# A change to a kernel

A Trainium2 kernel in raw Bass. Each change is traced through the code before it is run; then its result is given, and at the end why.

## The inputs

From the reference program:

~~~python
kernel_name = 'mk_adaln_d1_jaxref_r8_7e6d00'
_drawn_inputs = setup_inputs
def setup_inputs(seed: int=0):
    np.random.seed(seed)
    _w = jnp.asarray
    def _L0_attn_setup():
        import jax, jax.numpy as jnp
        import numpy as np
        B, S, D = (8, 256, 128)
        EPS = 1e-07
        def _loc_weights(steps):
            idx = jnp.arange(steps)
            location = jnp.abs(idx[None, :] - idx[:, None]).astype(jnp.float32)
            lw = 1.0 / (location + EPS) * (location != 0).astype(jnp.float32)
            return lw
        key = jax.random.key(seed)
        kx, kw = jax.random.split(key)
        x = jax.random.normal(kx, (B, S, D), dtype=jnp.float32)
        limit = float(np.sqrt(6.0 / (D + D)))
        W = jax.random.uniform(kw, (D, D), dtype=jnp.float32, minval=-limit, maxval=limit)
        b = jnp.zeros((D,), dtype=jnp.float32)
        return {'x': x, 'W': W, 'b': b}
    _L0_attn_in = _L0_attn_setup()
    def _L0_ffn_setup():
        import jax, jax.numpy as jnp
        import numpy as np
        D_MODEL, D_FF, N_EXPERTS, TOP_K = (128, 512, 8, 2)
        BATCH, SEQ = (2, 256)
        key = jax.random.key(seed)
        ks = jax.random.split(key, 10)
        s = 0.02
        return {'x': jax.random.normal(ks[0], (BATCH, SEQ, D_MODEL), jnp.float32), 'Wg': jax.random.normal(ks[1], (D_MODEL, N_EXPERTS), jnp.float32) * s, 'W1': jax.random.normal(ks[2], (N_EXPERTS, D_MODEL, D_FF), jnp.float32) * s, 'b1': jnp.zeros((N_EXPERTS, D_FF), jnp.float32), 'W2': jax.random.normal(ks[3], (N_EXPERTS, D_FF, D_MODEL), jnp.float32) * s, 'b2': jnp.zeros((N_EXPERTS, D_MODEL), jnp.float32), 'Ws1': jax.random.normal(ks[4], (D_MODEL, D_FF), jnp.float32) * s, 'bs1': jnp.zeros((D_FF,), jnp.float32), 'Ws2': jax.random.normal(ks[5], (D_FF, D_MODEL), jnp.float32) * s, 'bs2': jnp.zeros((D_MODEL,), jnp.float32)}
    _L0_ffn_in = _L0_ffn_setup()
    _L0_c = _w((lambda *s: np.random.randn(*s).astype(np.float32) * 0.05)(8, 128))
    _L0_wmod = _w((lambda *s: np.random.randn(*s).astype(np.float32) * 0.05)(128, 6 * 128) * 128 ** (-0.5))
    _d = {'L0_attn_x': _L0_attn_in['x'], 'L0_attn_W': _L0_attn_in['W'], 'L0_attn_b': _L0_attn_in['b'], 'L0_ffn_Wg': _L0_ffn_in['Wg'], 'L0_ffn_W1': _L0_ffn_in['W1'], 'L0_ffn_b1': _L0_ffn_in['b1'], 'L0_ffn_W2': _L0_ffn_in['W2'], 'L0_ffn_b2': _L0_ffn_in['b2'], 'L0_ffn_Ws1': _L0_ffn_in['Ws1'], 'L0_ffn_bs1': _L0_ffn_in['bs1'], 'L0_ffn_Ws2': _L0_ffn_in['Ws2'], 'L0_ffn_bs2': _L0_ffn_in['bs2'], 'L0_c': _L0_c, 'L0_wmod': _L0_wmod}
    _x0 = _d['L0_attn_x']
    _d['L0_attn_x'] = jax.random.normal(jax.random.fold_in(jax.random.key(seed), 1), (8, 1024, 128), dtype=_x0.dtype)
    del _x0
    return _d
def setup_inputs(seed=0):
    import zlib
    import numpy as np
    out = dict(_drawn_inputs(seed))
    spreads = {'L0_attn_b': (0.0, 0.8),
     'L0_ffn_b1': (0.0, 0.8),
     'L0_ffn_b2': (0.0, 0.462),
     'L0_ffn_bs1': (0.0, 0.8),
     'L0_ffn_bs2': (0.0, 0.336)}
    factors = {'L0_attn_W': 8.0,
     'L0_ffn_Wg': 2.872,
     'L0_ffn_W1': 5.207,
     'L0_ffn_W2': 4.073,
     'L0_ffn_Ws1': 3.706,
     'L0_ffn_Ws2': 2.849}
    for name, (base, spread) in spreads.items():
        noise = np.random.default_rng([zlib.crc32(name.encode()), seed]).standard_normal(out[name].shape)
        drawn = base * np.exp(spread * noise) if base else spread * noise
        out[name] = jnp.asarray(drawn.astype(out[name].dtype))
    for name, factor in factors.items():
        out[name] = (out[name] * factor).astype(out[name].dtype)
    return out
~~~

## The kernel

This version passes the check below. Parts that the changes do not touch are left out, as marked.

~~~python
from contextlib import ExitStack
import numpy as np
import concourse.bass as bass
from concourse import mybir
F32 = mybir.dt.float32
I32 = mybir.dt.int32
U32 = mybir.dt.uint32
ALU = mybir.AluOpType
ACT = mybir.ActivationFunctionType
AX = mybir.AxisListType
P = 128
B, S, D = 8, 1024, 128
G = S // P
T = B * S
E, F = 8, 512
C = F // P
TILE = 512
K = TILE // P
REGION = T + TILE
ROW = D + 2
ROW_TILES = 2 * T // TILE + E - 1
SPARE = E * REGION
X_ROWS = SPARE + TILE
Z_ROWS = 2 * T
NOWHERE = 2 * Z_ROWS
W2_AT, B1_AT, B2_AT = F, F + C * D, F + C * D + C
PACK = B2_AT + D
MOD = 6 * D
EPS_ATT = 1e-7
EPS_LN = 1e-5
SHARED_TILES = T // TILE
FRONT = 8
RING = 3
assert ROW_TILES % RING == 0
class Chain:
    def __init__(self, eng, sem, start):
        self.eng, self.sem, self.start, self.n = eng, sem, start, 0
    def __call__(self, ins, wait=True):
        ins.then_inc(self.sem, 1)
        self.n += 1
        if wait:
            self.eng.wait_ge(self.sem, self.now())
    def now(self):
        return self.start + self.n
def adaln_moe(nc, x, c_t, wmod, w_att, b_att, wg, packs, out):
    with ExitStack() as ctx:
        def sb(name, shape, dt=F32):
            return ctx.enter_context(nc.sbuf_tensor(name, shape, dt))
        def ps(name, shape):
            return ctx.enter_context(nc.psum_tensor(name, shape, F32))
        def sem(name):
            return ctx.enter_context(nc.semaphore(name))
        rows_x = nc.dram_tensor("rows_x", [X_ROWS, ROW], F32).ap()
        rows_z = nc.dram_tensor("rows_z", [Z_ROWS, D], F32).ap()
        ident = sb("ident", [P, P])
        offdiag = sb("offdiag", [P, P])
        before = sb("before", [P, P])
# ... lines 58 to 106 left out
        chosen = sb("chosen", [P, G, E])
        earlier = sb("earlier", [P, G + 1, E])
        carry = sb("carry", [P, E])
        place = sb("place", [P, G, E])
        slot_f = sb("slot_f", [P, 2, G])
# ... lines 112 to 140 left out
        def value_at(s):
            return value[:, s // 3, (s % 3) * (D + 1):(s % 3) * (D + 1) + D]
# ... lines 143 to 176 left out
        value_step = sem("value_step")
        value_used = sem("value_used")
        att_step = sem("att_step")
        rden_ready = sem("rden_ready")
# ... lines 181 to 185 left out
        ln2_mod_step = sem("ln2_mod_step")
        ln2_h = sem("ln2_h")
        second_rows = sem("second_rows")
        h2t_ps_ready = sem("h2t_ps_ready")
        h2t_staged = sem("h2t_staged")
        h2t_kept = sem("h2t_kept")
        logits_ps_ready = sem("logits_ps_ready")
        logits_ready = sem("logits_ready")
        route_step = sem("route_step")
        chosen_ready = sem("chosen_ready")
        gap_ready = sem("gap_ready")
        gap_exp = sem("gap_exp")
        rank_ps_ready = sem("rank_ps_ready")
        rank_used = sem("rank_used")
        slots_ready = sem("slots_ready")
        scattered = sem("scattered")
        total_ps_ready = sem("total_ps_ready")
        table_step = sem("table_step")
        table_ready = sem("table_ready")
        padded = sem("padded")
        x_loaded = [sem(f"x_loaded{i}") for i in range(RING)]
        w_loaded = [sem(f"w_loaded{i}") for i in range(RING)]
        xt_ps_ready = sem("xt_ps_ready")
        xt_ready = sem("xt_ready")
        up_ready = sem("up_ready")
        hidden_ready = sem("hidden_ready")
        down_ready = sem("down_ready")
        y_evac = sem("y_evac")
        y_step = sem("y_step")
        y_ready = sem("y_ready")
        y_sent = [sem(f"y_sent{i}") for i in range(RING)]
        z_loaded = [sem(f"z_loaded{i}") for i in range(2)]
        fin_step = sem("fin_step")
        fin_ready = sem("fin_ready")
        front_loaded = sem("front_loaded")
        front_step = sem("front_step")
        front_stored = sem("front_stored")
        stored = sem("stored")
        x_v = x.rearrange("(b p g) d -> p b (g d)", b=B, p=P, g=G)
        out_v = out.rearrange("(b p g) d -> b p (g d)", b=B, p=P, g=G)
        z_v = rows_z.rearrange("(k b p g) d -> k b p (g d)", k=2, b=B, p=P, g=G)
        ROUTE, CHOOSE = 26, 13
        z_half = [[hidden[2][:, 2 * i + k, :] for k in range(2)] for i in range(2)]
        z_front = [xhat[:, :, :], xhat2[:, :, :]]
        block = ctx.enter_context(nc.Block())
        def wait(eng, on, count):
            if not isinstance(count, int) or count > 0:
                eng.wait_ge(on, count)
        def exists(b):
            return not isinstance(b, int) or 0 <= b < B
        def batches(eng, batch):
            batch(0, 0)
            batch(1, 1)
            with eng.Fori(1, B // 2 - 1) as i:
                for par in range(2):
                    batch(2 * i + par, par)
            batch(B - 2, 0)
            batch(B - 1, 1)
        def wait_alone(eng, *waits):
            for on, v in waits:
                if not isinstance(v, int) or v > 0:
                    eng.wait_ge(on, v)
                    eng.sem_inc(places_passed, 1)
        @block.sync
        def _(sp):
# ... lines 251 to 263 left out
            def load_tile(j, i, par, first):
                if not first:
                    wait_alone(sp, (y_sent[par], 16 * K * i), (y_evac, FRONT + j - RING + 1))
                e = sp.value_load(table_e[0:1, bass.ds(j, 1)], min_val=0, max_val=E - 1)
                r = sp.value_load(table_r[0:1, bass.ds(j, 1)], min_val=0, max_val=SPARE)
                sp.dma_start(tile_x[par][:, :, :].rearrange("p k r -> p (k r)"),
                             rows_x[bass.ds(r, TILE), :].rearrange("(p k) r -> p (k r)", p=P)).then_inc(x_loaded[par], 16)
                sp.dma_start(w_exp[par][:, :], packs[bass.ds(e, 1), :, :].rearrange("e p n -> (e p) n")).then_inc(w_loaded[par], 16)
# ... lines 272 to 278 left out
            def load_results(b, half):
                for k in range(2):
                    sp.dma_start(z_half[half][k], z_v[k, bass.ds(b, 1), :, half * TILE:(half + 1) * TILE]
                                 .rearrange("b p n -> (b p) n")).then_inc(z_loaded[half], 16)
            def store(b, half):
                sp.wait_ge(fin_ready, 2 * b + half + 1 - FRONT)
                sp.dma_start(out_v[bass.ds(b, 1), :, half * TILE:(half + 1) * TILE].rearrange("b p n -> (b p) n"),
                             res[:, bass.ds(b * G + K * half, K), :].rearrange("p g d -> p (g d)")).then_inc(stored, 16)
# ... lines 287 to 296 left out
        def _(pool):
            step = Chain(pool, const_step, 0)
            nc.gpsimd.iota(lw_mask[:, :].rearrange("p (g q) -> p g q", q=P), pattern=[[1, 2 * G - 1], [G, P]],
                           base=-(G - 1), channel_multiplier=-G, allow_small_or_imprecise_dtypes=True).then_inc(distance_ready, 1)
# ... lines 301 to 312 left out
            step(nc.gpsimd.memset(h_ones[:, :, :, D:D + 1], 1.0), wait=False)
            step(nc.gpsimd.memset(carry[:, :], 0.0), wait=False)
            step(nc.gpsimd.memset(earlier[:, 0, :], 0.0), wait=False)
            step(nc.gpsimd.iota(expert_no[:, :, :], pattern=[[0, G], [1, E]], base=0, channel_multiplier=0,
                                allow_small_or_imprecise_dtypes=True), wait=False)
# ... lines 318 to 323 left out
            step(nc.gpsimd.iota(pad_rows[:, :, D:D + 1].bitcast(I32), pattern=[[0, K]], base=NOWHERE, channel_multiplier=0))
            nc.gpsimd.tensor_copy(carry[0:1, :], region_at[0:1, :]).then_inc(const_ready, 1)
            def rstd_1(b0, b1):
                pool.wait_ge(ln1_moments, b1)
                step = Chain(pool, ln1_pool_step, b0)
                rs = rstd[:, b0 * G:b1 * G]
                nc.gpsimd.tensor_scalar(rs, moments[:, b0 * G:b1 * G, 1], EPS_LN, None, ALU.add).then_inc(ln1_pool_step, b1 - b0)
                pool.wait_ge(ln1_pool_step, b1)
                nc.gpsimd.tensor_tensor(rs, rs, minus_half[:, 0:(b1 - b0) * G], ALU.pow).then_inc(ln1_rstd, b1 - b0)
            def modulation(b0, b1, start):
                pool.wait_ge(mod_evac, 2 * b1)
                step = Chain(pool, mod_step, start)
                for at in (0, 3):
                    shift_, scale, gate = (mod[:, b0:b1, at + i, :] for i in range(3))
                    sz = half_sign[:, b0:b1, :]
                    step(nc.gpsimd.tensor_scalar(scale, scale, 1.0, None, ALU.add), wait=False)
                    step(nc.gpsimd.tensor_scalar(sz, gate, 0.0, -0.5, ALU.is_ge, ALU.add))
                    step(nc.gpsimd.tensor_tensor(gate, gate, sz, ALU.mult))
                    step(nc.gpsimd.tensor_scalar(gate, gate, 0.125, 4.0, ALU.max, ALU.mult))
                    step(nc.gpsimd.tensor_tensor(gate, gate, sz, ALU.mult))
                    if at == 0:
                        step(nc.gpsimd.tensor_tensor(scale, scale, gate, ALU.mult), wait=False)
                        step(nc.gpsimd.tensor_tensor(shift_, shift_, gate, ALU.mult))
                return start + step.n
            def gate_rows(b, par):
                pool.wait_ge(ln1_xhat, b + 1)
                wait(pool, value_step, G * (b - 1))
                h = h_ones[:, par, :, 0:D]
                scale = mod[:, bass.ds(b, 1), 1, :].to_broadcast([P, G, D])
                shift_ = mod[:, bass.ds(b, 1), 0, :].to_broadcast([P, G, D])
                nc.gpsimd.tensor_tensor(h, xhat[:, :, :], scale, ALU.mult).then_inc(gate_step, 1)
                pool.wait_ge(gate_step, b + 1)
                nc.gpsimd.tensor_tensor(h, h, shift_, ALU.add).then_inc(gated, 1)
            def rstd_2(b):
                wait_alone(pool, (ln2_moments, b + 1))
                nc.gpsimd.tensor_scalar(rstd2[:, :], moments2[:, :, 1], EPS_LN, None, ALU.add).then_inc(ln2_pool_step, 1)
                pool.wait_ge(ln2_pool_step, b + 1)
                nc.gpsimd.tensor_tensor(rstd2[:, :], rstd2[:, :], minus_half[:, 0:G], ALU.pow).then_inc(ln2_rstd, 1)
            def expert_rows(b):
                pool.wait_ge(ln2_xhat, b + 1)
                pool.wait_ge(h2t_ps_ready, 2 * b + 2)
                wait(pool, scattered, 16 * 2 * G * b)
                wait(pool, second_rows, b)
                scale = mod[:, bass.ds(b, 1), 4, :].to_broadcast([P, G, D])
                shift_ = mod[:, bass.ds(b, 1), 3, :].to_broadcast([P, G, D])
                nc.gpsimd.tensor_tensor(xhat2[:, :, :], xhat2[:, :, :], scale, ALU.mult).then_inc(ln2_mod_step, 1)
                pool.wait_ge(ln2_mod_step, b + 1)
                nc.gpsimd.tensor_tensor(row_1[:, :, 0:D], xhat2[:, :, :], shift_, ALU.add).then_inc(ln2_h, 1)
            def scatter(b):
                wait_alone(pool, (slots_ready, b + 1))
                for k, rows in enumerate((row_1, row_2)):
                    if k == 1:
                        wait_alone(pool, (second_rows, b + 1))
                    for g in range(G):
                        nc.gpsimd.indirect_dma_start(rows_x[:, :], bass.IndirectOffsetOnAxis(ap=slot[:, k, g:g + 1], axis=0),
                                                     rows[:, g, :], None).then_inc(scattered, 16)
            def batch(b, par):
                if exists(b + 1):
                    gate_rows(b + 1, 1 - par)
                if exists(b - 2):
                    expert_rows(b - 2)
                if exists(b - 1):
                    rstd_2(b - 1)
                if exists(b - 2):
                    scatter(b - 2)
            rstd_1(0, 1)
            done = modulation(0, 1, 0)
            rstd_1(1, 2)
            gate_rows(0, 0)
            done = modulation(1, B, done)
            rstd_1(2, B)
            batches(pool, batch)
            expert_rows(B - 2)
            rstd_2(B - 1)
            scatter(B - 2)
            expert_rows(B - 1)
            scatter(B - 1)
            def send(j, par):
                wait_alone(pool, (y_ready, j + 1))
                for k in range(K):
                    nc.gpsimd.indirect_dma_start(rows_z[:, :], bass.IndirectOffsetOnAxis(ap=tile_x[par][:, k, D:D + 1].bitcast(I32), axis=0),
                                                 tile_y[par][:, k, :], None, bounds_check=Z_ROWS - 1, oob_is_err=False).then_inc(y_sent[par], 16)
            with pool.Fori(0, ROW_TILES // RING) as i:
                for par in range(RING):
                    send(RING * i + par, par)
# ... lines 409 to 411 left out
            with pool.Fori(0, FRONT // 2) as b:
# ... lines 413 to 415 left out
                pool.wait_ge(front_loaded, 32 * (b + 1))
                step = Chain(pool, front_step, 3 * b)
                gate = mod[:, bass.ds(b, 1), 5, :].to_broadcast([P, G, D])
                r = res[:, bass.ds(b * G, G), :]
# ... lines 420 to 427 left out
        def _(act):
# ... lines 429 to 434 left out
            nc.scalar.activation(silu[:, :], c_sb[:, :], ACT.Exp, scale=-1.0).then_inc(silu_exp, 1)
            def modulation(n0, n1):
                for n in range(n0, n1):
                    act.wait_ge(mod_ps_ready, n + 1)
                    nc.scalar.activation(mod[:, n // 2, 3 * (n % 2):3 * (n % 2) + 3, :].rearrange("p m d -> p (m d)"),
                                         score[:, n % 4, 0:MOD // 2], ACT.Copy).then_inc(mod_evac, 1)
            def normalise(b):
                act.wait_ge(ln1_ready, b + 1)
                wait(act, ht_ps_ready, 2 * b)
                wait_alone(act, (gated, b))
                for g in range(G):
                    at = b * G + g
                    ins = nc.scalar.activation(xhat[:, g, :], res[:, bass.ds(at, 1), :].rearrange("p o d -> p (o d)"), ACT.Identity,
                                               scale=rstd[:, bass.ds(at, 1)], bias=shift[:, bass.ds(at, 1)])
                ins.then_inc(ln1_xhat, 1)
            def transposed(b, par, half):
                wait_alone(act, (ht_ps_ready, 2 * b + half + 1))
                nc.scalar.activation(h_t[par][:, half * 512:half * 512 + 512], misc[:, :], ACT.Identity,
                                     scale=mod_col[:, 2, bass.ds(b, 1)], bias=mod_col[:, 0, bass.ds(b, 1)]).then_inc(ht_ready, 1)
            def queries(b, par, half):
                act.wait_ge(qt_ps_ready, 2 * b + half + 1)
                nc.scalar.activation(q_t[par][:, half * 512:half * 512 + 512], misc[:, :], ACT.Identity,
                                     bias=batt_sb[:, 0:1]).then_inc(qt_ready, 1)
            def weights(b, t):
                act.wait_ge(score_used, G * b + t + 1)
                nc.scalar.activation(prob[:, t % 4, :], prob[:, t % 4, :], ACT.Tanh).then_inc(tanh_done, 1)
                act.wait_ge(tanh_done, G * b + t + 1)
                nc.scalar.activation(prob[:, t % 4, :], prob[:, t % 4, :], ACT.Exp).then_inc(exp_done, 1)
            def second_copy(b):
                act.wait_ge(ln2_h, b + 1)
                nc.scalar.activation(row_2[:, :, 0:D], row_1[:, :, 0:D], ACT.Copy).then_inc(second_rows, 1)
            def stage_h2t(b, half):
                wait(act, logits_ps_ready, b)
                wait(act, h2t_kept, b)
                wait_alone(act, (h2t_ps_ready, 2 * b + half + 1))
                nc.scalar.activation(h2_ts[:, half * 512:half * 512 + 512], misc[:, :], ACT.Identity,
                                     scale=mod_col[:, 3, bass.ds(b, 1)], bias=mod_col[:, 1, bass.ds(b, 1)]).then_inc(h2t_staged, 1)
            def keep_h2t(b):
                wait_alone(act, (h2t_staged, 2 * b + 2))
                nc.scalar.activation(h2_t[:, bass.ds(b * S, S)], h2_ts[:, :], ACT.Copy).then_inc(h2t_kept, 1)
            def gap_exponent(b):
                act.wait_ge(gap_ready, b + 1)
                nc.scalar.activation(gap_e[:, :], gap[:, :], ACT.Exp).then_inc(gap_exp, 1)
            def batch(b, par):
                weights(b, 0)
                if exists(b - 2):
                    keep_h2t(b - 2)
                if exists(b + 1):
                    normalise(b + 1)
                weights(b, 1)
                if exists(b - 2):
                    gap_exponent(b - 2)
                weights(b, 2)
                weights(b, 3)
                if exists(b + 1):
                    transposed(b + 1, 1 - par, 0)
                weights(b, 4)
                if exists(b + 1):
                    transposed(b + 1, 1 - par, 1)
                if exists(b - 2):
                    second_copy(b - 2)
                weights(b, 5)
                if exists(b + 1):
                    queries(b + 1, 1 - par, 0)
                weights(b, 6)
                if exists(b + 1):
                    queries(b + 1, 1 - par, 1)
                if exists(b - 1):
                    stage_h2t(b - 1, 0)
                weights(b, 7)
                if exists(b - 1):
                    stage_h2t(b - 1, 1)
            modulation(0, 2)
            act.wait_ge(col_ready, 1)
            normalise(0)
            modulation(2, 2 * B)
            for half in range(2):
                transposed(0, 0, half)
            act.wait_ge(small_loaded, 48)
            for half in range(2):
                queries(0, 0, half)
            batches(act, batch)
            def relu(n, w, par):
                for c in range(C):
                    act.wait_ge(up_ready, C * n + c + 1)
                    nc.scalar.activation(hidden[par][:, c, :], score[:, c, :], ACT.Relu,
                                         bias=w[:, B1_AT + c:B1_AT + c + 1]).then_inc(hidden_ready, 1)
            keep_h2t(B - 2)
            gap_exponent(B - 2)
            act.wait_ge(value_step, G * B)
            act.wait_ge(shared_loaded, 16)
            relu(0, w_shared, 0)
            second_copy(B - 2)
            relu(1, w_shared, 1)
            stage_h2t(B - 1, 0)
            relu(2, w_shared, 0)
            stage_h2t(B - 1, 1)
            keep_h2t(B - 1)
            relu(3, w_shared, 1)
            gap_exponent(B - 1)
            for n in range(4, FRONT - 1):
                relu(n, w_shared, n % 2)
            second_copy(B - 1)
            relu(FRONT - 1, w_shared, 1)
            def expert(j, par):
                act.wait_ge(xt_ps_ready, j + 1)
                act.wait_ge(up_ready, C * (FRONT + j))
                nc.scalar.activation(tile_xt, xt_ps, ACT.Copy).then_inc(xt_ready, 1)
                relu(FRONT + j, w_exp[par], par)
# ... lines 544 to 550 left out
        def _(dve):
            lw_chain = Chain(dve, lw_step, 0)
            dve.wait_ge(distance_ready, 1)
            lw_chain(nc.vector.scalar_tensor_tensor(out=lw[:, :], in0=lw_mask[:, :], scalar=-1.0, in1=lw_mask[:, :], op0=ALU.mult, op1=ALU.max))
            step = Chain(dve, silu_step, 0)
            dve.wait_ge(silu_exp, 1)
            step(nc.vector.tensor_scalar(silu[:, :], silu[:, :], 1.0, None, ALU.add))
            step(nc.vector.reciprocal(silu[:, :], silu[:, :]))
            step(nc.vector.tensor_tensor(silu[:, :], silu[:, :], c_sb[:, :], ALU.mult))
            nc.vector.tensor_copy(silu_b[:, :, :], silu[:, :].rearrange("p (b o) -> p b o", o=1).to_broadcast([P, B, P])).then_inc(silu_ready, 1)
            def moments_of(b, st, mom, chain, done, rows):
                step = Chain(dve, chain, b)
                wait_alone(dve, rows, (done, b))
                for g in range(G):
                    ins = nc.vector.bn_stats(st[:, g, :], res[:, bass.ds(b * G + g, 1), :].rearrange("p o d -> p (o d)"))
                step(ins, wait=False)
                wait_alone(dve, (step.sem, step.now()))
                for g in range(G):
                    ins = nc.vector.bn_aggr(mom[:, g, :], st[:, g, :])
                ins.then_inc(done, 1)
            def moments_1(b):
                moments_of(b, stats, moments[:, b * G:(b + 1) * G, :], ln1_step, ln1_moments,
                           (x_in[min(b, 2)], 16 * (1 if b < 2 else B - 2)))
            def shift_1(b0, b1):
                dve.wait_ge(ln1_rstd, b1)
                nc.vector.scalar_tensor_tensor(out=shift[:, b0 * G:b1 * G], in0=moments[:, b0 * G:b1 * G, 0], scalar=-1.0,
                                               in1=rstd[:, b0 * G:b1 * G], op0=ALU.mult, op1=ALU.mult).then_inc(ln1_ready, b1 - b0)
            def moments_2(b):
                moments_of(b, stats2, moments2, ln2_step, ln2_moments, (value_used, b + 1))
            moments_1(0)
            dve.wait_ge(col_ps_ready, 1)
# ... lines 582 to 591 left out
            def normalise_2(b):
                dve.wait_ge(ln2_rstd, b + 1)
                wait(dve, ln2_h, b)
                for g in range(G):
                    ins = nc.vector.tensor_scalar(xhat2[:, g, :], res[:, bass.ds(b * G + g, 1), :].rearrange("p o d -> p (o d)"),
                                                  moments2[:, g, 0:1], rstd2[:, g:g + 1], ALU.subtract, ALU.mult)
                ins.then_inc(ln2_xhat, 1)
            def weigh(b, t):
                dve.wait_ge(score_ready, G * b + t + 1)
                wait(dve, value_step, G * b + t - 3)
                at = (G - 1 - t) * P
                nc.vector.tensor_tensor(prob[:, t % 4, :].rearrange("p (h n) -> p h n", h=2), score[:, 2 * (t % 2):2 * (t % 2) + 2, :],
                                        lw[:, at:at + S].rearrange("p (h n) -> p h n", h=2), ALU.mult).then_inc(score_used, 1)
            def clear_diagonal(b, t):
                dve.wait_ge(exp_done, G * b + t + 1)
                own = prob[:, t % 4, t * P:(t + 1) * P]
                nc.vector.tensor_tensor(own, own, offdiag[:, :], ALU.mult).then_inc(prob_ready, 1)
            def attend(b):
                dve.wait_ge(value_step, G * b + G)
                step = Chain(dve, att_step, b)
                for i in range(3):
                    n = min(3, G - 3 * i)
                    col = value[:, i, 0:n * (D + 1)].rearrange("p (s d) -> p s d", d=D + 1)[:, :, D]
                    ins = nc.vector.tensor_scalar(den[:, 3 * i:3 * i + n], col, EPS_ATT, None, ALU.add)
                step(ins)
                nc.vector.reciprocal(rden[:, :], den[:, :]).then_inc(rden_ready, 1)
                dve.wait_ge(rden_ready, b + 1)
                for s in range(G):
                    r = res[:, bass.ds(b * G + s, 1), :].rearrange("p o d -> p (o d)")
                    ins = nc.vector.scalar_tensor_tensor(out=r, in0=value_at(s), scalar=rden[:, s:s + 1], in1=r, op0=ALU.mult, op1=ALU.add)
                ins.then_inc(value_used, 1)
            def choose(b):
                dve.wait_ge(logits_ps_ready, b + 1)
                step = Chain(dve, route_step, ROUTE * b)
                nc.vector.tensor_copy(logits[:, :, :].rearrange("p g e -> p (g e)"), misc[:, 0:G * E]).then_inc(logits_ready, 1)
                wait_alone(dve, (logits_ready, b + 1))
                for g in range(G):
                    ins = nc.vector.max(top_v[:, g, :], logits[:, g, :])
                step(ins, wait=False)
                wait_alone(dve, (step.sem, step.now()))
                for g in range(G):
                    ins = nc.vector.max_index(top_i[:, g, :], top_v[:, g, :], logits[:, g, :])
                step(ins, wait=False)
                nc.vector.tensor_tensor(gap[:, :], top_v[:, :, 1], top_v[:, :, 0], ALU.subtract).then_inc(gap_ready, 1)
                dve.wait_ge(route_step, ROUTE * b + step.n)
                step(nc.vector.tensor_copy(top_f[:, :, :], top_i[:, :, :]))
                step(nc.vector.tensor_tensor(hot_1[:, :, :], expert_no[:, :, :], top_f[:, :, 0:1].to_broadcast([P, G, E]), ALU.is_equal), wait=False)
                step(nc.vector.tensor_tensor(hot_2[:, :, :], expert_no[:, :, :], top_f[:, :, 1:2].to_broadcast([P, G, E]), ALU.is_equal))
                step(nc.vector.tensor_tensor(chosen[:, :, :], hot_1[:, :, :], hot_2[:, :, :], ALU.add))
                wait(dve, rank_ps_ready, b)
                for g in range(G):
                    ins = nc.vector.tensor_tensor(earlier[:, g + 1, :], earlier[:, g, :], chosen[:, g, :], ALU.add)
                    if g < G - 1:
                        step(ins)
                ins.then_inc(chosen_ready, 1)
                assert step.n == CHOOSE, step.n
            def assign(b):
                step = Chain(dve, route_step, ROUTE * b + CHOOSE)
                dve.wait_ge(rank_ps_ready, b + 1)
                rank = misc[:, 0:E].rearrange("p (o e) -> p o e", o=1).to_broadcast([P, G, E])
                nc.vector.tensor_tensor(place[:, :, :], earlier[:, 0:G, :], rank, ALU.add).then_inc(rank_used, 1)
                step(nc.vector.tensor_tensor(carry[:, :], carry[:, :], earlier[:, G, :], ALU.add), wait=False)
                dve.wait_ge(rank_used, b + 1)
                step(nc.vector.tensor_tensor(hot_1[:, :, :], hot_1[:, :, :], place[:, :, :], ALU.mult), wait=False)
                step(nc.vector.tensor_tensor(hot_2[:, :, :], hot_2[:, :, :], place[:, :, :], ALU.mult))
                step(nc.vector.tensor_reduce(slot_f[:, 0, :], hot_1[:, :, :], AX.X, ALU.add), wait=False)
                step(nc.vector.tensor_reduce(slot_f[:, 1, :], hot_2[:, :, :], AX.X, ALU.add))
                dve.wait_ge(gap_exp, b + 1)
                step(nc.vector.tensor_scalar(gap_1[:, :], gap_e[:, :], 1.0, None, ALU.add))
                step(nc.vector.reciprocal(w_first[:, :], gap_1[:, :]))
                step(nc.vector.tensor_tensor(w_second[:, :], w_first[:, :], gap_e[:, :], ALU.mult))
                dve.wait_ge(ln2_h, b + 1)
                step(nc.vector.tensor_copy(slot[:, :, :], slot_f[:, :, :]), wait=False)
                step(nc.vector.tensor_copy(row_1[:, :, D + 1], w_first[:, :]), wait=False)
                step(nc.vector.tensor_copy(row_2[:, :, D + 1], w_second[:, :]), wait=False)
                step(nc.vector.tensor_copy(row_1[:, :, D].bitcast(I32), token_no[:, :]), wait=False)
                step(nc.vector.tensor_scalar(row_2[:, :, D].bitcast(I32), token_no[:, :], float(T), None, ALU.add))
                nc.vector.tensor_scalar(token_no[:, :], token_no[:, :], float(S), None, ALU.add).then_inc(slots_ready, 1)
                dve.wait_ge(slots_ready, b + 1)
                assert CHOOSE + step.n == ROUTE, step.n
            ahead = moments_1
            def batch(b, par):
                weigh(b, 0)
                if exists(b - 1):
                    clear_diagonal(b - 1, G - 1)
                if exists(b - 2):
                    choose(b - 2)
                if isinstance(b, int) and b == 0:
                    ahead(2)
                weigh(b, 1)
                clear_diagonal(b, 0)
                if exists(b - 1):
                    attend(b - 1)
                if isinstance(b, int) and b == 0:
                    ahead(3)
                weigh(b, 2)
                clear_diagonal(b, 1)
                if exists(b - 1):
                    moments_2(b - 1)
                if isinstance(b, int) and b == 0:
                    ahead(4)
                weigh(b, 3)
                clear_diagonal(b, 2)
                if exists(b - 2):
                    assign(b - 2)
                weigh(b, 4)
                clear_diagonal(b, 3)
                if exists(b - 1):
                    normalise_2(b - 1)
                if isinstance(b, int) and b == 0:
                    ahead(5)
                for t in range(5, G):
                    weigh(b, t)
                    clear_diagonal(b, t - 1)
                    if isinstance(b, int) and b == 0 and t < G - 1:
                        ahead(t + 1)
                if isinstance(b, int) and b == 0:
                    shift_1(2, B)
            batches(dve, batch)
            clear_diagonal(B - 1, G - 1)
            choose(B - 2)
            attend(B - 1)
            moments_2(B - 1)
            assign(B - 2)
            normalise_2(B - 1)
            def shared(n):
                par, half = n % 2, n % 2
                dve.wait_ge(down_ready, n + 1)
                step = Chain(dve, y_step, 2 * n)
                bias = w_shared[:, B2_AT:PACK].rearrange("p (o d) -> p o d", o=1).to_broadcast([P, K, D])
                step(nc.vector.tensor_tensor(tile_y[par][:, :, :], yacc[par].rearrange("p (k d) -> p k d", k=K), bias, ALU.add))
                gate = mod[:, n // 2:n // 2 + 1, 5, :].to_broadcast([P, K, D])
                step(nc.vector.tensor_tensor(tile_y[par][:, :, :], tile_y[par][:, :, :], gate, ALU.mult))
                r = res[:, (n // 2) * G + K * half:(n // 2) * G + K * half + K, :]
                nc.vector.tensor_tensor(r, r, tile_y[par][:, :, :], ALU.add).then_inc(y_evac, 1)
            shared(0)
            shared(1)
            choose(B - 1)
            shared(2)
            assign(B - 1)
            shared(3)
            dve.wait_ge(total_ps_ready, 1)
            step = Chain(dve, table_step, 0)
            step(nc.vector.tensor_tensor(count[:, :], misc[:, 0:E], region_at[:, :], ALU.subtract))
            step(nc.vector.tensor_scalar(count_i[:, :], count[:, :], float(TILE - 1), None, ALU.add))
            step(nc.vector.tensor_scalar(tiles_i[:, :], count_i[:, :], TILE.bit_length() - 1, None, ALU.arith_shift_right))
            step(nc.vector.tensor_copy(tiles_f[:, :], tiles_i[:, :]))
            step(nc.vector.tensor_copy(ends[:, 0:1], tiles_f[:, 0:1]))
            for e in range(1, E):
                step(nc.vector.tensor_tensor(ends[:, e:e + 1], ends[:, e - 1:e], tiles_f[:, e:e + 1], ALU.add))
            step(nc.vector.tensor_tensor(starts[:, :], ends[:, :], tiles_f[:, :], ALU.subtract))
            ends_b = ends[:, :].rearrange("p (o e) -> p o e", o=1).to_broadcast([P, ROW_TILES, E])
            tiles_b = tiles_f[:, :].rearrange("p (o e) -> p o e", o=1).to_broadcast([P, ROW_TILES, E])
            step(nc.vector.tensor_tensor(past[:, :, :], tile_no[:, :, :], ends_b, ALU.is_ge))
# ... lines 746 to 758 left out
            def expert(j, i, par, first=False):
                dve.wait_ge(down_ready, FRONT + j + 1)
                if not first:
                    dve.wait_ge(y_sent[par], 16 * K * i)
                bias = w_exp[par][:, B2_AT:PACK].rearrange("p (o d) -> p o d", o=1).to_broadcast([P, K, D])
# ... lines 764 to 775 left out
            with dve.Fori(FRONT // 2, B) as b:
                for half in range(2):
# ... lines 778 to 783 left out
                    dve.wait_ge(z_loaded[half], 32 * (b - FRONT // 2 + 1))
                    step = Chain(dve, fin_step, 3 * (2 * b + half - FRONT))
                    for k in range(2):
                        step(nc.vector.tensor_tensor(y, y, z_half[half][k].rearrange("p (k d) -> p k d", k=K), ALU.add))
# ... lines 788 to 792 left out
        def _(pe):
# ... lines 794 to 806 left out
            def misc_rows(src, half):
                for k in range(4):
                    ins = nc.tensor.transpose(misc[:, k * P:(k + 1) * P], src[:, 4 * half + k, :], ident[:, :])
                return ins
            def transpose_h(b, half):
                pe.wait_ge(ln1_xhat, b + 1)
                if half:
                    pe.wait_ge(ht_ready, 2 * b + 1)
                elif exists(b - 3):
                    pe.wait_ge(rank_used, b - 2)
                misc_rows(xhat, half).then_inc(ht_ps_ready, 1)
            def queries(b, par, half):
                pe.wait_ge(ht_ready, 2 * b + 2)
                if half:
                    pe.wait_ge(qt_ready, 2 * b + 1)
                nc.tensor.matmul(misc[:, :], watt_sb[:, :], h_t[par][:, half * 512:half * 512 + 512],
                                 start=True, stop=True).then_inc(qt_ps_ready, 1)
            def scores(b, par, t):
                if t == 0:
                    pe.wait_ge(qt_ready, 2 * b + 2)
                wait(pe, score_used, G * b + t - 1)
                for half in range(2):
                    ins = nc.tensor.matmul(score[:, 2 * (t % 2) + half, :], h_t[par][:, t * P:(t + 1) * P],
                                           q_t[par][:, half * 512:half * 512 + 512], start=True, stop=True)
                ins.then_inc(score_ready, 1)
            def values(b, par, t):
                pe.wait_ge(prob_ready, G * b + t + 1)
                if t == 0:
                    pe.wait_ge(gated, b + 1)
                    wait(pe, value_used, b)
                for s in range(G):
                    c0 = (s % 3) * (D + 1)
                    ins = nc.tensor.matmul(value[:, s // 3, c0:c0 + D + 1], prob[:, t % 4, s * P:(s + 1) * P], h_ones[:, par, t, :],
                                           start=(t == 0 and s % 3 == 0), stop=(t == G - 1), skip_group_check=True)
                ins.then_inc(value_step, 1)
            def transpose_h2(b, half):
                pe.wait_ge(ln2_xhat, b + 1)
                if half:
                    pe.wait_ge(h2t_staged, 2 * b + 1)
                misc_rows(xhat2, half).then_inc(h2t_ps_ready, 1)
            def gate_logits(b):
                pe.wait_ge(h2t_staged, 2 * b + 2)
                for g in range(G):
                    ins = nc.tensor.matmul(misc[:, g * E:(g + 1) * E], h2_ts[:, g * P:(g + 1) * P], wg_sb[:, :], start=True, stop=True)
                ins.then_inc(logits_ps_ready, 1)
            def ranks(b):
                pe.wait_ge(chosen_ready, b + 1)
                nc.tensor.matmul(misc[:, 0:E], before[:, :], earlier[:, G, :], start=True, stop=False)
                nc.tensor.matmul(misc[:, 0:E], ones[:, :], carry[:, :], start=False, stop=True).then_inc(rank_ps_ready, 1)
            def batch(b, par):
                scores(b, par, 0)
                if exists(b - 1):
                    values(b - 1, 1 - par, G - 2)
                if exists(b - 2):
                    gate_logits(b - 2)
                scores(b, par, 1)
                if exists(b - 1):
                    values(b - 1, 1 - par, G - 1)
                scores(b, par, 2)
                if exists(b - 2):
                    ranks(b - 2)
                scores(b, par, 3)
                values(b, par, 0)
                if exists(b + 1):
                    transpose_h(b + 1, 0)
                scores(b, par, 4)
                values(b, par, 1)
                if exists(b + 1):
                    transpose_h(b + 1, 1)
                scores(b, par, 5)
                values(b, par, 2)
                if exists(b + 1):
                    queries(b + 1, 1 - par, 0)
                scores(b, par, 6)
                values(b, par, 3)
                if exists(b + 1):
                    queries(b + 1, 1 - par, 1)
                values(b, par, 4)
                if exists(b - 1):
                    if exists(b + 1):
                        pe.wait_ge(qt_ready, 2 * b + 4)
                    else:
                        pe.wait_ge(rank_used, b - 1)
                    transpose_h2(b - 1, 0)
                scores(b, par, 7)
                values(b, par, 5)
                if exists(b - 1):
                    transpose_h2(b - 1, 1)
            transpose_h(0, 0)
            transpose_h(0, 1)
            pe.wait_ge(small_loaded, 48)
            queries(0, 0, 0)
            queries(0, 0, 1)
            batches(pe, batch)
            values(B - 1, 1, G - 2)
            gate_logits(B - 2)
            values(B - 1, 1, G - 1)
            def up(n, w, src, first=False):
                for c in range(C):
                    if not first:
                        pe.wait_ge(hidden_ready, C * (n - 1) + c + 1)
                    nc.tensor.matmul(score[:, c, :], w[:, c * P:(c + 1) * P], src, start=True, stop=True).then_inc(up_ready, 1)
            def down(n, w, par, first=False):
                if not first:
                    pe.wait_ge(y_evac, n - 1)
                for c in range(C):
                    pe.wait_ge(hidden_ready, C * n + c + 1)
                    for k in range(K):
                        ins = nc.tensor.matmul(yacc[par][:, k * D:(k + 1) * D], hidden[par][:, c, k * P:(k + 1) * P],
                                               w[:, W2_AT + c * D:W2_AT + (c + 1) * D],
                                               start=(c == 0 and k == 0), stop=(c == C - 1), skip_group_check=True)
                ins.then_inc(down_ready, 1)
            pe.wait_ge(h2t_kept, FRONT // 2)
            pe.wait_ge(shared_loaded, 16)
            pe.wait_ge(score_used, G * B)
            pe.wait_ge(value_used, B)
            def shared_up(n):
                up(n, w_shared, h2_t[:, n * TILE:(n + 1) * TILE], first=(n == 0))
            def shared_down(n):
                down(n, w_shared, n % 2, first=(n < 2))
            shared_up(0)
            shared_down(0)
            ranks(B - 2)
            shared_up(1)
            shared_down(1)
            pe.wait_ge(rank_used, B - 1)
            transpose_h2(B - 1, 0)
            shared_up(2)
            transpose_h2(B - 1, 1)
            shared_down(2)
            gate_logits(B - 1)
            shared_up(3)
            shared_down(3)
            ranks(B - 1)
            shared_up(4)
            pe.wait_ge(slots_ready, B)
            nc.tensor.matmul(misc[:, 0:E], ones[:, :], carry[:, :], start=True, stop=True).then_inc(total_ps_ready, 1)
            shared_down(4)
            for n in range(5, FRONT):
# ... lines 946 to 948 left out
            def transpose_rows(j, i, par, first=False):
                pe.wait_ge(x_loaded[par], 16 * (i + 1))
                if not first:
                    pe.wait_ge(xt_ready, j)
                for k in range(K):
                    ins = nc.tensor.transpose(xt_ps[:, k * P:(k + 1) * P], tile_x[par][:, k, 0:D], ident[:, :])
                ins.then_inc(xt_ps_ready, 1)
            def expert_up(j, i, par):
                pe.wait_ge(xt_ready, j + 1)
                pe.wait_ge(w_loaded[par], 16 * (i + 1))
                up(FRONT + j, w_exp[par], tile_xt)
            transpose_rows(0, 0, 0, True)
            def expert(i, par, last=False):
                j = RING * i + par
                expert_up(j, i, par)
                if not last:
                    transpose_rows(j + 1, i + (par + 1) // RING, (par + 1) % RING)
                down(FRONT + j, w_exp[par], par)
# ... lines 967 to 977 left out
def kernel(**inputs):
# ... lines 979 to 981 left out
    def chunks(w):
        return w.reshape(C, P, D).transpose(1, 0, 2).reshape(P, C * D)
    def pack(w1, b1, w2, b2):
        return np.concatenate([w1, chunks(w2), b1.reshape(C, P).T, np.broadcast_to(b2, (P, D))], axis=1)
# ... lines 986 to 993 left out
    args = [nc.dram_tensor(k, v.shape, mybir.dt.from_np(v.dtype), kind="ExternalInput").ap() for k, v in arrays.items()]
    args.append(nc.dram_tensor("out", (T, D), F32, kind="ExternalOutput").ap())
# ... lines 996 to 999 left out
~~~

## The check

Each version is built for the chip and then run in the instruction-level simulator with its race detector on. The run must end, and the outputs must be finite and agree with the reference within bounds. A version can fail by a data race, a semaphore race, a deadlock, NaN or inf, wrong values, a read of memory that it has not written, or a refusal by the build. The simulator fills memory that was never written with NaN and refuses most reads of bytes that still belong to an earlier tile. The race detector takes semaphore waits and drains, with what follows from them, as order. Queue order serves between TensorE's matmuls and transposes, except in the row-tile case below; on another engine it does not order a compute instruction's write after an earlier compute instruction's read, whatever the distance. It also counts as data races, when nothing orders them, two engines on one PSUM bank and 32-partition quadrant, reads included; two matmuls from different row tiles of one tiling mode into one bank and quadrant; and two Pool instructions in which different Q7 cores both read or both write the same 16 partitions, the cores being counted from each operand's start partition. A wait on an engine's compute instruction covers its earlier compute instructions. Most reads of SBUF or PSUM bytes last written under another tensor's name are refused, padding included.

## Change 1, to the kernel above

~~~diff
--- before.py
+++ after.py
@@ -197,6 +197,7 @@
         gap_exp = sem("gap_exp")
         rank_ps_ready = sem("rank_ps_ready")
         rank_used = sem("rank_used")
+        carried = sem("carried")
         slots_ready = sem("slots_ready")
         scattered = sem("scattered")
         total_ps_ready = sem("total_ps_ready")
@@ -224,7 +225,7 @@
         x_v = x.rearrange("(b p g) d -> p b (g d)", b=B, p=P, g=G)
         out_v = out.rearrange("(b p g) d -> b p (g d)", b=B, p=P, g=G)
         z_v = rows_z.rearrange("(k b p g) d -> k b p (g d)", k=2, b=B, p=P, g=G)
-        ROUTE, CHOOSE = 26, 13
+        ROUTE, CHOOSE = 25, 13
         z_half = [[hidden[2][:, 2 * i + k, :] for k in range(2)] for i in range(2)]
         z_front = [xhat[:, :, :], xhat2[:, :, :]]
         block = ctx.enter_context(nc.Block())
@@ -380,6 +381,9 @@
             def batch(b, par):
                 if exists(b + 1):
                     gate_rows(b + 1, 1 - par)
+                if isinstance(b, int) and b == 0:
+                    rstd_1(2, B)
+                    modulation(2, B, done)
                 if exists(b - 2):
                     expert_rows(b - 2)
                 if exists(b - 1):
@@ -387,11 +391,9 @@
                 if exists(b - 2):
                     scatter(b - 2)
             rstd_1(0, 1)
-            done = modulation(0, 1, 0)
             rstd_1(1, 2)
+            done = modulation(0, 2, 0)
             gate_rows(0, 0)
-            done = modulation(1, B, done)
-            rstd_1(2, B)
             batches(pool, batch)
             expert_rows(B - 2)
             rstd_2(B - 1)
@@ -477,33 +479,35 @@
                 nc.scalar.activation(gap_e[:, :], gap[:, :], ACT.Exp).then_inc(gap_exp, 1)
             def batch(b, par):
                 weights(b, 0)
-                if exists(b - 2):
-                    keep_h2t(b - 2)
-                if exists(b + 1):
-                    normalise(b + 1)
-                weights(b, 1)
+                if isinstance(b, int) and b == 0:
+                    normalise(1)
                 if exists(b - 2):
                     gap_exponent(b - 2)
+                weights(b, 1)
+                if exists(b + 1):
+                    transposed(b + 1, 1 - par, 0)
                 weights(b, 2)
+                if exists(b + 1):
+                    transposed(b + 1, 1 - par, 1)
                 weights(b, 3)
                 if exists(b + 1):
-                    transposed(b + 1, 1 - par, 0)
+                    queries(b + 1, 1 - par, 0)
                 weights(b, 4)
                 if exists(b + 1):
-                    transposed(b + 1, 1 - par, 1)
+                    queries(b + 1, 1 - par, 1)
                 if exists(b - 2):
                     second_copy(b - 2)
                 weights(b, 5)
-                if exists(b + 1):
-                    queries(b + 1, 1 - par, 0)
+                if exists(b - 1):
+                    stage_h2t(b - 1, 0)
+                if exists(b + 2):
+                    normalise(b + 2)
                 weights(b, 6)
-                if exists(b + 1):
-                    queries(b + 1, 1 - par, 1)
-                if exists(b - 1):
-                    stage_h2t(b - 1, 0)
+                if exists(b - 1):
+                    stage_h2t(b - 1, 1)
                 weights(b, 7)
                 if exists(b - 1):
-                    stage_h2t(b - 1, 1)
+                    keep_h2t(b - 1)
             modulation(0, 2)
             act.wait_ge(col_ready, 1)
             normalise(0)
@@ -519,7 +523,6 @@
                     act.wait_ge(up_ready, C * n + c + 1)
                     nc.scalar.activation(hidden[par][:, c, :], score[:, c, :], ACT.Relu,
                                          bias=w[:, B1_AT + c:B1_AT + c + 1]).then_inc(hidden_ready, 1)
-            keep_h2t(B - 2)
             gap_exponent(B - 2)
             act.wait_ge(value_step, G * B)
             act.wait_ge(shared_loaded, 16)
@@ -645,13 +648,15 @@
                         step(ins)
                 ins.then_inc(chosen_ready, 1)
                 assert step.n == CHOOSE, step.n
-            def assign(b):
-                step = Chain(dve, route_step, ROUTE * b + CHOOSE)
+            def take_ranks(b):
                 dve.wait_ge(rank_ps_ready, b + 1)
                 rank = misc[:, 0:E].rearrange("p (o e) -> p o e", o=1).to_broadcast([P, G, E])
                 nc.vector.tensor_tensor(place[:, :, :], earlier[:, 0:G, :], rank, ALU.add).then_inc(rank_used, 1)
-                step(nc.vector.tensor_tensor(carry[:, :], carry[:, :], earlier[:, G, :], ALU.add), wait=False)
+                nc.vector.tensor_tensor(carry[:, :], carry[:, :], earlier[:, G, :], ALU.add).then_inc(carried, 1)
+            def assign(b):
+                step = Chain(dve, route_step, ROUTE * b + CHOOSE)
                 dve.wait_ge(rank_used, b + 1)
+                dve.wait_ge(carried, b + 1)
                 step(nc.vector.tensor_tensor(hot_1[:, :, :], hot_1[:, :, :], place[:, :, :], ALU.mult), wait=False)
                 step(nc.vector.tensor_tensor(hot_2[:, :, :], hot_2[:, :, :], place[:, :, :], ALU.mult))
                 step(nc.vector.tensor_reduce(slot_f[:, 0, :], hot_1[:, :, :], AX.X, ALU.add), wait=False)
@@ -672,10 +677,8 @@
             ahead = moments_1
             def batch(b, par):
                 weigh(b, 0)
-                if exists(b - 1):
-                    clear_diagonal(b - 1, G - 1)
                 if exists(b - 2):
-                    choose(b - 2)
+                    take_ranks(b - 2)
                 if isinstance(b, int) and b == 0:
                     ahead(2)
                 weigh(b, 1)
@@ -707,10 +710,12 @@
                         ahead(t + 1)
                 if isinstance(b, int) and b == 0:
                     shift_1(2, B)
+                if exists(b - 1):
+                    choose(b - 1)
+                clear_diagonal(b, G - 1)
             batches(dve, batch)
-            clear_diagonal(B - 1, G - 1)
-            choose(B - 2)
             attend(B - 1)
+            take_ranks(B - 2)
             moments_2(B - 1)
             assign(B - 2)
             normalise_2(B - 1)
@@ -728,6 +733,7 @@
             shared(1)
             choose(B - 1)
             shared(2)
+            take_ranks(B - 1)
             assign(B - 1)
             shared(3)
             dve.wait_ge(total_ps_ready, 1)
@@ -858,40 +864,40 @@
                 if exists(b - 1):
                     values(b - 1, 1 - par, G - 2)
                 if exists(b - 2):
-                    gate_logits(b - 2)
+                    ranks(b - 2)
                 scores(b, par, 1)
                 if exists(b - 1):
                     values(b - 1, 1 - par, G - 1)
+                if exists(b + 1):
+                    transpose_h(b + 1, 0)
                 scores(b, par, 2)
-                if exists(b - 2):
-                    ranks(b - 2)
+                if exists(b + 1):
+                    transpose_h(b + 1, 1)
                 scores(b, par, 3)
                 values(b, par, 0)
                 if exists(b + 1):
-                    transpose_h(b + 1, 0)
+                    queries(b + 1, 1 - par, 0)
                 scores(b, par, 4)
                 values(b, par, 1)
                 if exists(b + 1):
-                    transpose_h(b + 1, 1)
+                    queries(b + 1, 1 - par, 1)
                 scores(b, par, 5)
                 values(b, par, 2)
-                if exists(b + 1):
-                    queries(b + 1, 1 - par, 0)
-                scores(b, par, 6)
-                values(b, par, 3)
-                if exists(b + 1):
-                    queries(b + 1, 1 - par, 1)
-                values(b, par, 4)
                 if exists(b - 1):
                     if exists(b + 1):
                         pe.wait_ge(qt_ready, 2 * b + 4)
                     else:
                         pe.wait_ge(rank_used, b - 1)
                     transpose_h2(b - 1, 0)
+                scores(b, par, 6)
+                values(b, par, 3)
+                if exists(b - 1):
+                    transpose_h2(b - 1, 1)
+                values(b, par, 4)
                 scores(b, par, 7)
                 values(b, par, 5)
                 if exists(b - 1):
-                    transpose_h2(b - 1, 1)
+                    gate_logits(b - 1)
             transpose_h(0, 0)
             transpose_h(0, 1)
             pe.wait_ge(small_loaded, 48)
@@ -899,8 +905,8 @@
             queries(0, 0, 1)
             batches(pe, batch)
             values(B - 1, 1, G - 2)
-            gate_logits(B - 2)
             values(B - 1, 1, G - 1)
+            ranks(B - 2)
             def up(n, w, src, first=False):
                 for c in range(C):
                     if not first:
@@ -919,14 +925,13 @@
             pe.wait_ge(h2t_kept, FRONT // 2)
             pe.wait_ge(shared_loaded, 16)
             pe.wait_ge(score_used, G * B)
-            pe.wait_ge(value_used, B)
             def shared_up(n):
                 up(n, w_shared, h2_t[:, n * TILE:(n + 1) * TILE], first=(n == 0))
             def shared_down(n):
                 down(n, w_shared, n % 2, first=(n < 2))
             shared_up(0)
+            pe.wait_ge(value_used, B)
             shared_down(0)
-            ranks(B - 2)
             shared_up(1)
             shared_down(1)
             pe.wait_ge(rank_used, B - 1)
~~~

### Trace

1. Hunks in order.
- New semaphore `carried`; `ROUTE` 26 to 25.
- Pool: `rstd_1(2, B)` and the rest of the modulation move into batch 0 after `gate_rows(1)`; `done = modulation(0, 2, 0)` now precedes `gate_rows(0)`. Touches `rstd`, `mod`, `half_sign`, `mod_step`, `ln1_rstd`.
- ACT batch: `normalise(b + 2)` after `weights(b, 5)`, with `normalise(1)` kept in batch 0; `transposed`, `queries`, `stage_h2t`, `keep_h2t`, `gap_exponent` shift earlier. Touches `xhat`, `misc`, `h2_ts`, `h2_t`. The tail loses `keep_h2t(B - 2)`.
- DVE: `take_ranks` splits off `assign`; `choose(b - 1)` and `clear_diagonal(b, G - 1)` close the batch; the tail gains `take_ranks` calls.
- PE: the `misc` users are reordered, `gate_logits(b - 1)` closes the batch, `ranks(b - 2)` opens it, and the `value_used` wait moves below `shared_up(0)`.

2. Route counts. `choose` asserts 13. `assign` now steps `hot_1`, `hot_2`, two reduces (4), three gap steps (7) and five tail steps (12): 13 + 12 = 25, equal to `ROUTE`. The chain order is `choose(b)`, then `assign(b)`, then `choose(b + 1)`, with `choose(b + 1)` at the end of batch b + 2 and `assign(b)` earlier in that batch. `dve.wait_ge(carried, b + 1)` stands in for the removed step's share of later waits. The assertion holds.

3. Pool start. `modulation(0, 2, 0)` waits `mod_evac` >= 4. ACT gives 2 by `modulation(0, 2)`, then runs `normalise(0)`, which needs `ln1_ready` >= 1. Does that need the Pool modulation? `shift_1` waits only on `ln1_rstd`, and `rstd_1(0, 1)` and `rstd_1(1, 2)` stand before the modulation. ACT then reaches `modulation(2, 2 * B)`. In batch 0 `gate_rows(1, 1)` waits `ln1_xhat` >= 2, given by ACT's `normalise(1)` after `weights(0, 0)`. That one needs `ln1_ready` 2, `ht_ps_ready` 2 and `gated` 1, all supplied before. `modulation(2, B)` writes slices 2 to 7 only, apart from those read for batches 0 and 1. No blockage here. DVE lines 582 to 591 are left out; the `shift_1` calls for batches 0 and 1 are expected among them.

4. `misc` on PE. Batch b order: `ranks(b-2)`, `transpose_h(b+1)` twice, `queries(b+1)` twice, `transpose_h2(b-1)` twice, `gate_logits(b-1)`.
- `ranks(b-2)` waits `chosen_ready` b - 1, which follows the logits copy in `choose(b-2)`.
- `transpose_h(b+1, 0)` waits `rank_used` b - 1, hence after the read in `take_ranks(b-2)`. For b = 0 and 1 no ranks exist, and `scores(b, par, 0)` has waited `qt_ready` 2b + 2, so the last query read is over.
- `transpose_h2(b-1, 0)` waits `qt_ready` 2b + 4; for b = 7 it waits `rank_used` 6, which is `take_ranks(5)`.
- `gate_logits(b-1)` waits `h2t_staged` 2b.
Each writer of the bank waits for the last reader.

5. ACT against DVE in batch 0, which has a new early `normalise`. ACT order: `weights(0,0)`, `normalise(1)`, `weights(0,1)`, `transposed(1,.,0)`, `weights(0,2)`, `transposed(1,.,1)`, `weights(0,3)`, `queries(1,.,0)`, `weights(0,4)`, `queries(1,.,1)`, `weights(0,5)`, then, since `exists(2)`, `normalise(2)`, and only then `weights(0,6)`.
`normalise(2)` begins `act.wait_ge(ln1_ready, b + 1)`, which is `ln1_ready` >= 3. Who gives the third increment?
`ln1_ready` is incremented in `shift_1(b0, b1)` by `b1 - b0`. Batches 0 and 1 give 2. The rest comes from `shift_1(2, B)`, which adds 6.

6. Where `shift_1(2, B)` sits on DVE. In batch 0 it follows the whole loop
`for t in range(5, G): weigh(b, t); clear_diagonal(b, t - 1)`.
Trips:
- t = 5: `weigh(0,5)`, `clear_diagonal(0,4)` waits `exp_done` >= 5, `ahead(6)`.
- t = 6: `weigh(0,6)`, `clear_diagonal(0,5)` waits `exp_done` >= 6, `ahead(7)`.
- t = 7: `weigh(0,7)`, `clear_diagonal(0,6)` waits `exp_done` >= 7.
Only after that comes `shift_1(2, B)`.
`exp_done` is incremented once per `weights`. Before `normalise(2)`, ACT has issued `weights(0,0)` to `weights(0,5)`, six increments. The seventh belongs to `weights(0,6)`, behind `normalise(2)` on ACT.
So ACT waits for `ln1_ready` 3, which DVE issues after `exp_done` 7, which ACT issues after that wait. This is a cycle.

7. Can a hidden line break it? Lines 582 to 591 run before the DVE batches. A third legitimate `ln1_ready` there would need `ln1_rstd` beyond 2, from `rstd_1(2, B)`, which waits `ln1_moments` >= 8; the eighth comes from `ahead(7)` inside batch 0. A `shift_1` for batch 2 before the batches would itself stall. The old order was safe because `normalise(2)` came in batch 1, after `shift_1(2, B)`. Waits on ACT and DVE block their own in-order streams, and the Trainium skill (PSUM page) states the ScalarE and VectorE queues are strict FIFO, so `weights(0,6)` cannot pass.

8. Does DVE get as far as t = 7 without other trouble? `weigh(0,7)` waits `score_ready` 8 and `value_step` 4. PE issues `scores(0,0,7)` after `values(0,0,4)`, which needs `prob_ready` 5 from `clear_diagonal(0,4)`. Reached. `scores(0,0,7)` also needs `score_used` 6, given. No other relief exists.

9. Remaining places, briefly. `normalise(b+2)` overwrites `xhat` only after `ht_ps_ready` 2b + 4 and `gated` b + 2, both covering the readers of rows b + 1. `keep_h2t(b-1)` reads `h2_ts` after `h2t_staged` 2b, and the next `stage_h2t` waits `h2t_kept`. `shared_up(0)` writes only `score`, guarded by `score_used` 64; `yacc` writes come after the moved `value_used` wait. These places stay ordered.

10. Weighing. The one fault found is the cycle of steps 5 and 6: it involves fixed waits in the first batch, so it holds on every schedule, and nothing before it on the changed paths is seen to race. The forecast is a hang in batch 0, with ACT stopped at `ln1_ready` >= 3 and DVE at `exp_done` >= 7.

Verdict before the run: it deadlocks (chance of passing: 3 in 100).

### Result

The version deadlocked.

~~~text
DeadlockException: Deadlock detected!
simulate(): machine quiescent with 41 timeline(s) still parked — deadlock:
  Core 0: DVE waits for ACT, ACT waits for DVE.
  The program has branches, so an instruction said to be still to come may never run.
  Core 0: DVE is stuck at I-242
~~~

## Trying a fix

Steps 5 and 6 found this fault. The message's "DVE waits for ACT, ACT waits for DVE" fits `exp_done` >= 7 against `ln1_ready` >= 3; I-242 names the stuck DVE instruction. `shift_1(2, B)` must follow `ahead(7)` but precede the `exp_done` >= 7 wait, keeping `normalise(b + 2)` early.

~~~diff
--- before.py
+++ after.py
@@ -709,6 +709,6 @@
                     if isinstance(b, int) and b == 0 and t < G - 1:
                         ahead(t + 1)
-                if isinstance(b, int) and b == 0:
-                    shift_1(2, B)
+                    if isinstance(b, int) and b == 0 and t == G - 2:
+                        shift_1(2, B)
                 if exists(b - 1):
                     choose(b - 1)
~~~

At t = 6 DVE has waited only for `exp_done` 6, which ACT gives before `normalise(2)`. `shift_1(2, B)` then needs `ln1_rstd` 8; Pool reaches `rstd_1(2, B)` after `gate_rows(1, 1)`, and `ahead(7)` completes its moments, so the cycle opens. No count or space changes. The later batches, never reached by ACT or DVE in the failed run, could still hide a race or a second stall; their printed waits trace cleanly, but left-out lines keep some doubt. Chance of passing: 84 in 100.

The patched version passed the check.

The pass confirms that the cycle is gone and that no second fault shows in the simulator; the patched version was not run on a chip. The patch cures the fault and keeps the early `normalise(b + 2)`. It gives up one overlap: in batch 0, DVE now waits for `ln1_rstd` 8 before `weigh(0, 7)` and `clear_diagonal(0, 6)`. No run tested the other moved hunks alone.

## Why change 1 failed

The deciding rule is in the code: each engine's stream runs in program order and its waits block it. Before the change ACT had issued all eight `weights` of batch 0 before it asked for the third `ln1_ready`, so nothing that DVE needed in order to reach `shift_1(2, B)` stood behind that wait. A chip would hang as well: the skill's PSUM page gives ScalarE and VectorE strict FIFO queues. Not run there.

The trace in hindsight. The forecast of a hang was right. Steps 5 and 6 decided it and hold, and step 8 rightly shows that DVE can reach the seventh wait. Step 3 rested on left-out lines for the first `shift_1` calls; step 7 bounded that gap, since the eighth `ln1_moments` comes from `ahead(7)` inside batch 0. The trace named no second fault, and the patched version, which keeps the reordered `misc` users and `keep_h2t(b - 1)`, passed in agreement with steps 4 and 9.

To carry over. When a prefetch moves one batch earlier on one engine, trace the first batch separately: find where the producer of its input is issued, and check whether that producer waits on work queued behind the moved call.
